# Graph attention, feed-forward block and top-1 mixture of experts over nodes

A Trainium2 kernel in raw Bass, and a series of changes to it. Each change is traced through the code, then its result is given.

The kernel handles 3125 nodes as 25 tiles of 125 and 100000 edges, which it turns into adjacency rows in `adj` by one-hot matmuls over 352 groups of four steps. An attention phase then fetches each tile's rows, forms scores in PSUM, takes a shifted softmax over the edges and multiplies by `V`; a last phase runs the feed-forward block, picks one expert per node and adds the expert output. Each engine runs its own instruction stream, and `skewed` places the front of tile t + 1 before the back of tile t on each engine that uses it. Many buffers have two slots or are PSUM banks, and named semaphores with one count per tile, chunk or group order writers and readers. Chains on one engine are ordered by such a semaphore or by `Order`, which waits on a semaphore after each instruction.

## The inputs

The reference program's inputs, by name, type and shape:

~~~text
x: float32 [3125, 256]
src: int32 [100000]
dst: int32 [100000]
edge_weight: float32 [100000]
L0_gnn_wq: float32 [256, 256]
L0_gnn_bq: float32 [256]
L0_gnn_wk: float32 [256, 256]
L0_gnn_bk: float32 [256]
L0_gnn_wv: float32 [256, 256]
L0_gnn_bv: float32 [256]
L0_gnn_ws: float32 [256, 256]
L0_gnn_bs: float32 [256]
L0_gnn_we: float32 [1, 1]
L0_gnn_be: float32 [1]
L0_gnn_g1: float32 [256]
L0_gnn_b1: float32 [256]
L0_gnn_g2: float32 [256]
L0_gnn_b2: float32 [256]
L0_gnn_w_ff1: float32 [256, 512]
L0_gnn_b_ff1: float32 [512]
L0_gnn_w_ff2: float32 [512, 256]
L0_gnn_b_ff2: float32 [256]
L0_ffn_router_w: float32 [32, 256]
L0_ffn_router_b: float32 [32]
L0_ffn_W1: float32 [32, 256, 64]
L0_ffn_b1: float32 [32, 64]
L0_ffn_W2: float32 [32, 64, 256]
L0_ffn_b2: float32 [32, 256]
~~~

## The kernel

This version passes the check below. Parts that the changes do not touch are left out, as marked.

~~~python
import concourse.bass as bass
from concourse import mybir
from contextlib import ExitStack
F32 = mybir.dt.float32
BF16 = mybir.dt.bfloat16
I32 = mybir.dt.int32
U32 = mybir.dt.uint32
ALU = mybir.AluOpType
ACT = mybir.ActivationFunctionType
AX = mybir.AxisListType.X
N, D, E = 3125, 256, 100000
FF = 2 * D
NEXP, HID = 32, 64
EPS = 1e-5
RSQRT = float(0x5F3759DF)
NEWTON = 3
NORM = 5 + 3 * NEWTON
P = 128
TILE = 125
NT = N // TILE
KH = D // P
CHUNK = 128
NC = -(-E // CHUNK)
EROW = NC
WIN = 5
NW = N // WIN
STEPS = NC + NW - 1
GROUP = 4
NG = -(-STEPS // (2 * GROUP)) * 2
SLOTS = NG * GROUP
SBLK = SLOTS // P
CB = -(-NC // P)
LO = 128
ROW = NT * LO
BIG = 1e30
MAGIC = 12582912.0
SHIFT = 30.0
SCALE = float(D) ** -0.5
NM = NEXP * HID // P
SCH = [(c, min(512, ROW - c)) for c in range(0, ROW, 512)]
TRG = [(g, min(4, NT - g)) for g in range(0, NT, 4)]
class Order:
    def __init__(self, eng, sem, per=None):
        self.eng, self.sem, self.per, self.base, self.n = eng, sem, per, 0, 0
    def begin(self, t):
        self.base, self.n = t * self.per, 0
    def end(self):
        assert self.n == self.per, (self.n, self.per)
    def __call__(self, ins, mark=None):
        ins.then_inc(self.sem, 1)
        self.n += 1
        self.eng.wait_ge(self.sem, self.base + self.n)
        if mark is not None:
            self.eng.sem_inc(mark, 1)
def gnn_moe(nc, x, src, dst, edge_weight, wq, bq, wk, bk, wv, bv, ws, bs, we, be, g1, b1, g2, b2,
            w_ff1, b_ff1, w_ff2, b_ff2, router_w, router_b, W1, eb1, W2, eb2, out):
    ctx = ExitStack()
    with ctx:
        def sb(name, shape, dt=F32):
            return ctx.enter_context(nc.sbuf_tensor(name, shape, dt))
        def sem(name):
            return ctx.enter_context(nc.semaphore(name))
        code_lin = nc.dram_tensor("code_lin", [NC, CHUNK], F32)
        lo_lin = nc.dram_tensor("lo_lin", [NC, CHUNK], F32)
        val_lin = nc.dram_tensor("val_lin", [NC, CHUNK], F32)
        last_lin = nc.dram_tensor("last_lin", [NW], U32)
        adj = nc.dram_tensor("adj", [SLOTS * WIN, ROW], F32)
        ident = sb("ident", [P, P])
        ones = sb("ones", [P, P])
        iota_row = sb("iota_row", [P, P])
# ... lines 71 to 73 left out
        pmod = sb("pmod", [P, 1])
        sel = sb("sel", [NEXP, NM, 2, HID], BF16)
        wq_sb = sb("wq_sb", [P, KH, D])
        wk_sb = sb("wk_sb", [P, KH, D])
# ... lines 78 to 80 left out
        wf2_sb = sb("wf2_sb", [P, FF // P, D])
        rw_sb = sb("rw_sb", [P, KH, NEXP])
        w2_sb = sb("w2_sb", [P, NM, D])
        eb2_sb = sb("eb2_sb", [NEXP, D])
# ... lines 85 to 98 left out
        V = sb("V", [TILE, NT, D])
        x1_buf = sb("x1", [P, NT * D])
        x1 = x1_buf[0:TILE, :].rearrange("p (t d) -> p t d", d=D)
        ARENA = 17024
        arena = sb("arena", [P, ARENA])
        at = [0]
        def view(cols):
            at[0] += cols
            assert at[0] <= ARENA, at[0]
            return arena[:, at[0] - cols:at[0]]
# ... lines 109 to 124 left out
        Z = view(2 * ROW).rearrange("p (s c) -> p s c", s=2)
        PT = view(NT * TILE).rearrange("p (j d) -> p j d", j=NT)
        at[0] = 0
        def two(*shape):
            n = 2
            for d in shape:
                n *= d
            v = view(n)
            if len(shape) == 1:
                return v.rearrange("p (s c) -> p s c", s=2)
            return v.rearrange("p (s a c) -> p s a c", s=2, a=shape[0])
# ... lines 136 to 140 left out
        def small(cols):
            x1_at[0] += cols
            assert x1_at[0] <= NT * D
            return x1_buf[:, x1_at[0] - cols:x1_at[0]]
# ... lines 145 to 154 left out
        wrow = sb("wrow", [P, NW // TILE], U32)
        arow0 = sb("arow0", [P, NT], U32)
        arowf = sb("arowf", [P, NT])
        arow = sb("arow", [P, NT], U32)
        gidx = sb("gidx", [P, 2], U32)
        gath = small(2 * 3 * CHUNK).rearrange("p (s c e) -> p s c e", s=2, c=3)
# ... lines 161 to 163 left out
        qT = sb("qT", [P, 2, KH, TILE])
        st6 = sb("st6", [TILE, 6])
        mv = sb("mv", [TILE, 2])
        rstd = sb("rstd", [TILE, 1])
# ... lines 168 to 173 left out
        rden = sb("rden", [TILE, 2])
        yt = sb("yt", [TILE, D])
        mx8 = sb("mx8", [TILE, 8])
        ix8 = sb("ix8", [TILE, 8], U32)
        ixf = sb("ixf", [TILE, 1])
        bank = [ctx.enter_context(nc.psum_tensor(f"bank{i}", [P, 512], F32)) for i in range(8)]
        pads_set, edges_in, chunks_in, scal_in, params_in = (sem(n) for n in (
            "pads_set", "edges_in", "chunks_in", "scal_in", "params_in"))
        pool_ord, consts_set = sem("pool_ord"), sem("consts_set")
        dve_mark, pool_mark = sem("dve_mark"), sem("pool_mark")
        dve_ord, diag_set, rows_bc = sem("dve_ord"), sem("diag_set"), sem("rows_bc")
        guard_set, val_set, tab_stored = sem("guard_set"), sem("val_set"), sem("tab_stored")
        code_set, idx_set, rel_set, tabT_done, tab_set, keep_set = (sem(n) for n in (
            "code_set", "idx_set", "rel_set", "tabT_done", "tab_set", "keep_set"))
        gath_in = [sem("gath_in0"), sem("gath_in1")]
        last_set, last_stored, last_in, arow_set = (sem(n) for n in ("last_set", "last_stored", "last_in", "arow_set"))
        kx_in = [sem("kx_in0"), sem("kx_in1")]
        kh_ready, khT_ps, khT_ready, k_ps, v_ps, k_ready, v_ready, kv_ord = (sem(n) for n in (
            "kh_ready", "khT_ps", "khT_ready", "k_ps", "v_ps", "k_ready", "v_ready", "kv_ord"))
        cur_set, x_ready, y_ready, prod_done, acc_ord, stage_ready = (sem(n) for n in (
            "cur_set", "x_ready", "y_ready", "prod_done", "acc_ord", "stage_ready"))
        stored = [sem("stored0"), sem("stored1")]
        x_in = [sem("x_in0"), sem("x_in1")]
        a_in = [sem("a_in0"), sem("a_in1")]
        (h_ready, hT_ps, hT_ready, q_ps, q_ready, gidx_set, mask_set, s_ready, s_used, nmax_set, e_ready, p_ready,
         front_ord, tr_ready, pt_ready, attn_done, o_used, back_ord, norm_set, x1_ready) = (sem(n) for n in (
            "h_ready", "hT_ps", "hT_ready", "q_ps", "q_ready", "gidx_set", "mask_set", "s_ready", "s_used", "nmax_set",
            "e_ready", "p_ready", "front_ord", "tr_ready", "pt_ready", "attn_done", "o_used", "back_ord", "norm_set", "x1_ready"))
        cx_in = [sem("cx_in0"), sem("cx_in1")]
        (x1c_set, x1T_ps, x1T_set, f1_ps, g_set, f2_ps, y2_set, cf_ord, x2_set, xf_set, xfT_ps, xfT_set, lg_ps, lg_used,
         hot_set, ohT_ps, oh_set, hm_ps, hm_set, moe_ps, o_set, ix_set) = (sem(n) for n in (
            "x1c_set", "x1T_ps", "x1T_set", "f1_ps", "g_set", "f2_ps", "y2_set", "cf_ord", "x2_set", "xf_set", "xfT_ps",
            "xfT_set", "lg_ps", "lg_used", "hot_set", "ohT_ps", "oh_set", "hm_ps", "hm_set", "moe_ps", "o_set", "ix_set"))
        w1_in = sem("w1_in")
        out_done = [sem("out_done0"), sem("out_done1")]
        NWB = NW // TILE
        EDGE_DMAS, CHUNK_DMAS = 9, 3
        pad0 = E - (P - 1) * EROW
        x_t = x.rearrange("(t p) d -> p t d", p=TILE)
        out_t = out.rearrange("(t p) d -> p t d", p=TILE)
        adj_v = adj.ap().rearrange("(s d) (h l) -> (d h) s l", d=WIN, l=LO)
        def lin(t):
            return t.ap().rearrange("c e -> (c e)").rearrange("(p j) -> p j", j=EROW)
        def node_tile(v, t):
            return v[:, bass.ds(t, 1), :].rearrange("p t d -> p (t d)")
        def skewed(eng, front, back):
            front(0, 0, 0)
            with eng.Fori(0, NT // 2) as i:
                front(2 * i + 1, 1, i)
                back(2 * i, 0, i)
                front(2 * i + 2, 0, i + 1)
                back(2 * i + 1, 1, i)
            back(NT - 1, 0, NT // 2)
        def grouped(eng, first, rest, last=None):
            first()
            with eng.Fori(0, NG // 2 - 1) as i:
                rest(2 * i + 2, 0, i + 1)
                rest(2 * i + 3, 1, i + 1)
            if last:
                last()
        def wait_from(eng, s, value):
            if not (isinstance(value, int) and value <= 0):
                eng.wait_ge(s, value)
        params = []
        def param(dst_ap, src_ap):
            params.append((dst_ap, src_ap))
        for w_sb, w in ((wk_sb, wk), (wv_sb, wv), (wq_sb, wq), (ws_sb, ws), (wf1_sb, w_ff1), (wf2_sb, w_ff2)):
            param(w_sb[:, :, :], w.rearrange("(k p) n -> p k n", p=P))
# ... lines 242 to 252 left out
        def _(sp):
# ... lines 254 to 275 left out
            sp.dma_start(last_lin.ap().rearrange("(b p) -> p b", p=TILE), wrow[0:TILE, :],
                         allow_slow_non_contiguous=True).then_inc(last_stored, 16)
            sp.wait_ge(last_stored, 16)
            spread = last_lin.ap().rearrange("(t a) -> a t", a=TILE // WIN)
            for b in range(WIN):
                sp.dma_start(arow0[b:TILE:WIN, :], spread, allow_slow_non_contiguous=True).then_inc(last_in, 16)
            def load(t, s, u):
                wait_from(sp, kh_ready, t - 1)
                sp.dma_start(xt[:, s, :], node_tile(x_t, t)).then_inc(kx_in[s], 16)
            load(0, 0, 0)
            with sp.Fori(0, NT // 2) as i:
                load(2 * i + 1, 1, i)
                load(2 * i + 2, 0, i + 1)
            def put(g, s, u):
                sp.wait_ge(stage_ready, g + 1)
                sp.dma_start(adj_v[:, bass.ds(g * GROUP, GROUP), :], stage[0:TILE, s, :, :]).then_inc(stored[s], 16)
            grouped(sp, lambda: (put(0, 0, 0), put(1, 1, 0)), put)
            def load_x(t, s, u):
                wait_from(sp, h_ready, t - 1)
                sp.dma_start(xt[:, s, :], node_tile(x_t, t)).then_inc(x_in[s], 16)
            sp.wait_ge(kh_ready, NT)
            load_x(0, 0, 0)
            with sp.Fori(0, NT // 2) as i:
                load_x(2 * i + 1, 1, i)
                load_x(2 * i + 2, 0, i + 1)
            sp.wait_ge(s_used, len(SCH) * NT)
            for k in range(KH):
                sp.dma_start(w1_sb[:, k, :, :], W1[:, k * P:(k + 1) * P, :].rearrange("e p h -> p e h")).then_inc(w1_in, 16)
            def load_c(t, s, u):
                wait_from(sp, x2_set, t - 1)
                sp.dma_start(xt[:, s, :], node_tile(x_t, t)).then_inc(cx_in[s], 16)
            def put_o(t, s, u):
                sp.wait_ge(o_set, t + 1)
                sp.dma_start(node_tile(out_t, t), o_sb[0:TILE, s, :]).then_inc(out_done[s], 16)
            sp.wait_ge(h_ready, NT)
            skewed(sp, load_c, put_o)
            sp.wait_ge(out_done[0], 16 * (NT // 2 + 1))
            sp.wait_ge(out_done[1], 16 * (NT // 2))
        @block.gpsimd
        def _(pool):
            order = Order(pool, pool_ord)
            nc.gpsimd.memset(ident[:, :], 0.0).then_inc(pool_ord, 1)
            nc.gpsimd.memset(sel[:, :, :, :], 0.0).then_inc(pool_ord, 1)
            order.n = 2
            nc.gpsimd.memset(ones[:, :], 1.0).then_inc(consts_set, 1)
            nc.gpsimd.memset(kT[:, :, :, TILE:LO], 0.0).then_inc(consts_set, 1)
# ... lines 322 to 327 left out
            nc.gpsimd.iota(win_col[:, :], [[TILE, NWB]], base=0, channel_multiplier=1,
                           allow_small_or_imprecise_dtypes=True).then_inc(consts_set, 1)
            pool.wait_ge(pool_ord, 2)
            nc.gpsimd.affine_select(out=ident[:, :], in_=ident[:, :], compare_op=ALU.not_equal, fill=1.0, base=0,
                                    pattern=[[-1, P]], channel_multiplier=1).then_inc(consts_set, 1)
            nc.gpsimd.affine_select(out=sel[:, :, :, :], in_=sel[:, :, :, :], compare_op=ALU.not_equal, fill=1.0, base=0,
                                    pattern=[[-2, NM], [-1, 2], [0, HID]], channel_multiplier=1).then_inc(consts_set, 1)
            pool.wait_ge(idx_set, 1)
            pool.wait_ge(tab_stored, 3 * 16)
            for b in range(SBLK):
                if b >= 2:
                    pool.wait_ge(tabT_done, b - 1)
                for c, t in enumerate((code_lin, lo_lin, val_lin)):
                    nc.gpsimd.indirect_dma_start(
                        gath[:, b % 2, c, :], None, t.ap()[:, :],
                        bass.IndirectOffsetOnAxis(ap=cidx[:, b:b + 1], axis=0)).then_inc(gath_in[b % 2], 16)
            def one_hot(g, s, u):
                if not (isinstance(g, int) and g < 2):
                    pool.wait_ge(prod_done, g - 1)
                nc.gpsimd.tensor_copy(cur[:, s, :, :], cv_tab[:, bass.ds(g * GROUP, GROUP), :]).then_inc(cur_set, 1)
                pool.wait_ge(cur_set, g + 1)
                pool.sem_inc(pool_mark, 1)
                for k in range(GROUP):
                    ins = nc.gpsimd.tensor_scalar(Xs[:, s, k, :], iota_row[:, 0:TILE], cur[:, s, k, 0:1],
                                                  cur[:, s, k, 1:2], ALU.is_equal, ALU.mult)
                ins.then_inc(x_ready, 1)
            pool.wait_ge(tab_set, SBLK)
            grouped(pool, lambda: (one_hot(0, 0, 0), one_hot(1, 1, 0)), one_hot)
            pool.wait_ge(arow_set, 1)
            for s in range(2):
                pool.wait_ge(stored[s], 16 * (NG // 2))
            def fetch(t, s, u):
                wait_from(pool, p_ready, t - 1)
                nc.gpsimd.tensor_copy(gidx[0:TILE, s:s + 1], arow[0:TILE, bass.ds(t, 1)]).then_inc(gidx_set, 1)
                pool.wait_ge(gidx_set, t + 1)
                pool.sem_inc(pool_mark, 1)
                nc.gpsimd.indirect_dma_start(
                    A_sb[0:TILE, s, :], None, adj.ap()[:, :],
                    bass.IndirectOffsetOnAxis(ap=gidx[0:TILE, s:s + 1], axis=0)).then_inc(a_in[s], 16)
            fetch(0, 0, 0)
            with pool.Fori(0, NT // 2) as i:
                fetch(2 * i + 1, 1, i)
                fetch(2 * i + 2, 0, i + 1)
            pool.wait_ge(x1_ready, NT)
            def pick(t, s, u):
                wait_from(pool, y2_set, t - 1)
                nc.gpsimd.tensor_copy(x1c[0:TILE, s, :], node_tile(x1, t)).then_inc(x1c_set, 1)
            pick(0, 0, 0)
            with pool.Fori(0, NT // 2) as i:
                pick(2 * i + 1, 1, i)
                pick(2 * i + 2, 0, i + 1)
        @block.scalar
        def _(act):
            for nm in ("we", "be"):
                act.dma_start(rows[nm][0][:, :], rows[nm][1].rearrange("a b -> (a b)").partition_broadcast(P) if nm == "we" else rows[nm][1].partition_broadcast(P)).then_inc(scal_in, 16)
            for dst_ap, src_ap in params:
                act.dma_start(dst_ap, src_ap, allow_slow_non_contiguous=True).then_inc(params_in, 16)
            act.wait_ge(guard_set, 1)
            nc.scalar.activation(t_e[:, 0:EROW], t_e[:, 0:EROW], ACT.Exp).then_inc(val_set, 1)
            for b in range(SBLK):
# ... lines 388 to 394 left out
            def k_front(t, s, u):
                act.wait_ge(khT_ps, t + 1)
                wait_from(act, v_ps, t - 1)
                nc.scalar.copy(hT[:, s, :, :], bank[2 + s][:, 0:KH * TILE].rearrange("p (k t) -> p k t", k=KH)).then_inc(khT_ready, 1)
            def k_back(t, s, u):
                act.wait_ge(k_ps, t + 1)
                if isinstance(t, int) and t == NT - 1:
                    pass
                for m in range(KH):
                    ins = nc.scalar.activation(kT[:, m, bass.ds(t, 1), 0:TILE].rearrange("p a l -> p (a l)"),
                                               bank[4 + s][:, m * TILE:(m + 1) * TILE], ACT.Identity, bias=bk_col[:, m:m + 1])
                ins.then_inc(k_ready, 1)
            act.wait_ge(consts_set, 8)
            skewed(act, k_front, k_back)
            nc.scalar.mul(bqs_col[:, :], bq_col[:, :], SCALE).then_inc(q_ready, 1)
            def front(t, s, u):
                act.wait_ge(hT_ps, t + 1)
                wait_from(act, attn_done, t - 1)
                nc.scalar.copy(hT[:, s, :, :], bank[6][:, 0:KH * TILE].rearrange("p (k t) -> p k t", k=KH)).then_inc(hT_ready, 1)
                act.wait_ge(q_ps, t + 1)
                if isinstance(t, int):
                    act.wait_ge(q_ready, 1)
                for m in range(KH):
                    ins = nc.scalar.activation(qT[:, s, m, :], bank[7][:, m * TILE:(m + 1) * TILE], ACT.Identity,
                                               bias=bqs_col[:, m:m + 1], scale=SCALE)
                ins.then_inc(q_ready, 1)
                act.wait_ge(nmax_set, t + 1)
                nc.scalar.activation(Z[0:TILE, s, :], Z[0:TILE, s, :], ACT.Exp, bias=nmax[:, s:s + 1]).then_inc(e_ready, 1)
            def back(t, s, u):
                wait_from(act, attn_done, t)
                for g, (j, n) in enumerate(TRG):
                    act.wait_ge(tr_ready, len(TRG) * t + g + 1)
                    nc.scalar.copy(PT[0:TILE, j:j + n, :], bank[3 + g % 2][0:TILE, 0:n * TILE].rearrange(
                        "p (n d) -> p n d", n=n)).then_inc(pt_ready, 1)
            skewed(act, front, back)
            def c_front(t, s, u):
                act.wait_ge(x1T_ps, t + 1)
                nc.scalar.copy(x1T[:, s, :, :], bank[0][:, 0:KH * TILE].rearrange("p (k t) -> p k t", k=KH)).then_inc(x1T_set, 1)
                act.wait_ge(f1_ps, t + 1)
                for m in range(FF // P):
                    ins = nc.scalar.activation(gT[:, s, m, :], bank[1][:, m * TILE:(m + 1) * TILE], ACT.Gelu_apprx_tanh,
                                               bias=bf1_col[:, m:m + 1])
                ins.then_inc(g_set, 1)
                act.wait_ge(xfT_ps, t + 1)
                wait_from(act, moe_ps, t - 1)
                nc.scalar.copy(xfT[:, s, :, :], bank[3][:, 0:KH * TILE].rearrange("p (k t) -> p k t", k=KH)).then_inc(xfT_set, 1)
            def c_back(t, s, u):
                for q in range(NM // 4):
                    act.wait_ge(hm_ps, NM // 4 * t + q + 1)
                    for j in range(4):
                        m = 4 * q + j
                        ins = nc.scalar.activation(hmT[:, s, m, :], bank[6 + q % 2][:, j * TILE:(j + 1) * TILE], ACT.Relu,
                                                   bias=eb1_col[:, m:m + 1])
                    ins.then_inc(hm_set, 1)
            skewed(act, c_front, c_back)
        @block.vector
        def _(dve):
            V_ = nc.vector
# ... lines 453 to 510 left out
            od(V_.tensor_copy(srcf[:, ed], si[:, ed]))
            od(V_.tensor_scalar(hi_e[:, ed], srcf[:, ed], 1.0 / TILE, 0.5 / TILE - 0.5, ALU.mult, ALU.add))
            od(V_.tensor_scalar_add(hi_e[:, ed], hi_e[:, ed], MAGIC))
            od(V_.tensor_scalar_add(hi_e[:, ed], hi_e[:, ed], -MAGIC))
            od(V_.scalar_tensor_tensor(code_e[:, ed], dstf[:, ed], float(NT), hi_e[:, ed], ALU.mult, ALU.add))
            V_.scalar_tensor_tensor(srcf[:, ed], hi_e[:, ed], -float(TILE), srcf[:, ed], ALU.mult, ALU.add).then_inc(code_set, 1)
            for b in range(SBLK):
                if b == 0:
                    dve.wait_ge(rows_bc, 2)
                ins = V_.tensor_scalar(diag[:, b, :], ident[:, :], cnt[:, b:b + 1], None, ALU.mult)
            ins.then_inc(diag_set, 1)
            dve.wait_ge(rows_bc, 3)
# ... lines 523 to 526 left out
            od(V_.memset(keep_tab[:, 0:1], 0.0))
            od(V_.tensor_scalar(pmod[:, :], step_col[:, 0:1], 1.0 / WIN, 0.5 / WIN - 0.5, ALU.mult, ALU.add))
            od(V_.tensor_scalar_add(pmod[:, :], pmod[:, :], MAGIC))
            od(V_.tensor_scalar_add(pmod[:, :], pmod[:, :], -MAGIC))
            od(V_.scalar_tensor_tensor(pmod[:, :], pmod[:, :], -float(WIN), step_col[:, 0:1], ALU.mult, ALU.add))
            dve.wait_ge(last_in, 16 * WIN)
            od(V_.tensor_copy(arowf[0:TILE, :], arow0[0:TILE, :]))
            od(V_.tensor_scalar_add(arowf[0:TILE, :], arowf[0:TILE, :], pmod[0:TILE, 0:1]))
            V_.tensor_copy(arow[0:TILE, :], arowf[0:TILE, :]).then_inc(arow_set, 1)
            for b in range(SBLK):
                dve.wait_ge(gath_in[b % 2], 3 * 16 * (b // 2 + 1))
                V_.tensor_scalar_add(gath[:, b % 2, 0, :], gath[:, b % 2, 0, :], wneg[:, b:b + 1]).then_inc(rel_set, 1)
            def norm(order, src_ap, out_ap):
                order(V_.bn_stats(st6[:, :], src_ap), dve_mark)
                order(V_.bn_aggr(mv[:, :], st6[:, :]))
                order(V_.tensor_scalar_add(var[:, :], mv[:, 1:2], EPS))
                order(V_.tensor_single_scalar(rstd[:, :].bitcast(I32), var[:, :].bitcast(I32), 1, ALU.logical_shift_right))
                order(V_.tensor_scalar(rstd[:, :].bitcast(I32), rstd[:, :].bitcast(I32), -1.0, RSQRT, ALU.mult, ALU.add))
                for _ in range(NEWTON):
                    order(V_.scalar_tensor_tensor(half[:, :], rstd[:, :], var[:, 0:1], rstd[:, :], ALU.mult, ALU.mult))
                    order(V_.tensor_scalar(half[:, :], half[:, :], -0.5, 1.5, ALU.mult, ALU.add))
                    order(V_.tensor_tensor(rstd[:, :], rstd[:, :], half[:, :], ALU.mult))
                return V_.tensor_scalar(out_ap, src_ap, mv[:, 0:1], rstd[:, 0:1], ALU.subtract, ALU.mult)
            k_ord = Order(dve, kv_ord, NORM)
            dve.wait_ge(params_in, 16 * len(params))
            def k_front(t, s, u):
                k_ord.begin(t)
                dve.wait_ge(kx_in[s], 16 * (u + 1))
                wait_from(dve, khT_ps, t - 1)
                norm(k_ord, xt[:, s, :], h[:, s, :]).then_inc(kh_ready, 1)
                k_ord.end()
            def k_back(t, s, u):
                dve.wait_ge(v_ps, t + 1)
                V_.tensor_tensor(node_tile(V, t), bank[6 + s][0:TILE, 0:D], row["bv"][0:TILE, :], ALU.add).then_inc(v_ready, 1)
            skewed(dve, k_front, k_back)
            def columns(g, s, u):
                if not (isinstance(g, int) and g < 2):
                    dve.wait_ge(prod_done, g - 1)
                V_.tensor_tensor(Ys[:, s, :, :], iota_row[:, :].unsqueeze(1).to_broadcast([P, GROUP, LO]),
                                 lo_tab[:, bass.ds(g * GROUP, GROUP)].unsqueeze(2).to_broadcast([P, GROUP, LO]),
                                 ALU.is_equal).then_inc(y_ready, 1)
            a_ord = Order(dve, acc_ord, GROUP - 1)
            def sums(g, s, u):
                a_ord.begin(g)
                dve.wait_ge(prod_done, g + 1)
                wait_from(dve, stored[s], 16 * u)
                if not (isinstance(g, int) and g < 1):
                    dve.wait_ge(stage_ready, g)
                for k in range(GROUP):
                    prev = stage[0:TILE, s, k - 1, :] if k else stage[0:TILE, 1 - s, GROUP - 1, :]
                    ps = bank[s][0:TILE, k * LO:(k + 1) * LO]
                    if isinstance(g, int) and g == 0 and k == 0:
                        ins = V_.tensor_copy(stage[0:TILE, s, k, :], ps)
                    else:
                        ins = V_.scalar_tensor_tensor(stage[0:TILE, s, k, :], prev,
                                                      keep_tab[0:TILE, bass.ds(g * GROUP + k, 1)], ps, ALU.mult, ALU.add)
                    if k < GROUP - 1:
                        a_ord(ins)
                ins.then_inc(stage_ready, 1)
                a_ord.end()
            dve.wait_ge(tab_set, SBLK)
            columns(0, 0, 0)
            columns(1, 1, 0)
            sums(0, 0, 0)
            with dve.Fori(0, NG // 2 - 1) as i:
                columns(2 * i + 2, 0, i + 1)
                sums(2 * i + 1, 1, i)
                columns(2 * i + 3, 1, i + 1)
                sums(2 * i + 2, 0, i + 1)
            sums(NG - 1, 1, NG // 2 - 1)
            f_ord = Order(dve, front_ord, NORM + 1 + 1)
            b_ord = Order(dve, back_ord, NORM + 4)
            pool_free = [None]
            def front(t, s, u):
                f_ord.begin(t)
                dve.wait_ge(x_in[s], 16 * (u + 1))
                wait_from(dve, hT_ps, t - 1)
                norm(f_ord, xt[:, s, :], h[:, s, :]).then_inc(h_ready, 1)
                dve.wait_ge(a_in[s], 16 * (u + 1))
                wait_from(dve, tr_ready, len(TRG) * (t - 1))
                f_ord(V_.tensor_scalar(Z[0:TILE, s, :], A_sb[0:TILE, s, :], 0.0, -BIG, ALU.is_equal, ALU.mult))
                for b, (c, n) in enumerate(SCH):
                    dve.wait_ge(s_ready, len(SCH) * t + b + 1)
                    dve.sem_inc(dve_mark, 1)
                    V_.tensor_tensor_reduce(out=Z[0:TILE, s, c:c + n], in0=bank[b % 3][0:TILE, 0:n], in1=Z[0:TILE, s, c:c + n],
                                            scale=1.0, scalar=-BIG, op0=ALU.add, op1=ALU.max,
                                            accum_out=mx[:, b:b + 1]).then_inc(s_used, 1)
                dve.wait_ge(s_used, len(SCH) * (t + 1))
                f_ord(V_.tensor_reduce(mxr[:, :], mx[:, 0:len(SCH)], AX, ALU.max))
                V_.tensor_scalar(nmax[:, s:s + 1], mxr[:, :], -1.0, SHIFT, ALU.mult, ALU.add).then_inc(nmax_set, 1)
                dve.wait_ge(e_ready, t + 1)
                V_.tensor_tensor_reduce(out=Z[0:TILE, s, :], in0=Z[0:TILE, s, :], in1=A_sb[0:TILE, s, :], scale=1.0,
                                        scalar=0.0, op0=ALU.mult, op1=ALU.add, accum_out=den[:, s:s + 1]).then_inc(p_ready, 1)
                f_ord.end()
            def back(t, s, u):
                b_ord.begin(t)
                dve.wait_ge(p_ready, t + 1)
                b_ord(V_.tensor_scalar_max(rden[:, s:s + 1], den[:, s:s + 1], 1e-37))
                b_ord(V_.reciprocal(rden[:, s:s + 1], rden[:, s:s + 1]))
                dve.wait_ge(attn_done, t + 1)
                b_ord(V_.scalar_tensor_tensor(yt[:, :], bank[5][0:TILE, 0:D], rden[:, s:s + 1], h[:, s, :], ALU.mult, ALU.add))
                V_.tensor_tensor(yt[:, :], yt[:, :], bank[5][0:TILE, D:2 * D], ALU.add).then_inc(o_used, 1)
                dve.wait_ge(o_used, t + 1)
                b_ord(V_.tensor_tensor(yt[:, :], yt[:, :], row["bs"][0:TILE, :], ALU.add))
                x1_t = node_tile(x1, t)
                ins = norm(b_ord, yt[:, :], yt[:, :])
                ins.then_inc(norm_set, 1)
                dve.wait_ge(norm_set, 2 * t + 1)
                V_.tensor_tensor(yt[:, :], yt[:, :], row["g1"][0:TILE, :], ALU.mult).then_inc(norm_set, 1)
                dve.wait_ge(norm_set, 2 * t + 2)
                V_.tensor_tensor(x1_t, yt[:, :], row["b1"][0:TILE, :], ALU.add).then_inc(x1_ready, 1)
                b_ord.end()
            skewed(dve, front, back)
            c_ord = Order(dve, cf_ord, 2 * NORM + 6)
            def c_front(t, s, u):
                c_ord.begin(t)
                dve.wait_ge(f2_ps, t + 1)
                dve.wait_ge(x1c_set, t + 1)
                V_.tensor_tensor(y2[0:TILE, s, :], bank[2][0:TILE, 0:D], x1c[0:TILE, s, :], ALU.add).then_inc(y2_set, 1)
                dve.wait_ge(y2_set, t + 1)
                c_ord(V_.tensor_tensor(y2[0:TILE, s, :], y2[0:TILE, s, :], row["bf2"][0:TILE, :], ALU.add))
                c_ord(norm(c_ord, y2[0:TILE, s, :], y2[0:TILE, s, :]))
                c_ord(V_.tensor_tensor(y2[0:TILE, s, :], y2[0:TILE, s, :], row["g2"][0:TILE, :], ALU.mult))
                c_ord(V_.tensor_tensor(y2[0:TILE, s, :], y2[0:TILE, s, :], row["b2"][0:TILE, :], ALU.add))
                dve.wait_ge(cx_in[s], 16 * (u + 1))
                V_.tensor_tensor(x2[0:TILE, s, :], y2[0:TILE, s, :], xt[:, s, :], ALU.add).then_inc(x2_set, 1)
                dve.wait_ge(x2_set, t + 1)
                wait_from(dve, xfT_ps, t - 1)
                norm(c_ord, x2[0:TILE, s, :], xf[0:TILE, s, :]).then_inc(xf_set, 1)
                dve.wait_ge(lg_ps, t + 1)
                V_.tensor_tensor(lg[0:TILE, s, :], bank[4][0:TILE, 0:NEXP], row["rb"][0:TILE, :], ALU.add).then_inc(lg_used, 1)
                dve.wait_ge(lg_used, t + 1)
                dve.sem_inc(dve_mark, 1)
                c_ord(V_.max(mx8[:, :], lg[0:TILE, s, :]), dve_mark)
                c_ord(V_.max_index(ix8[:, :], mx8[:, :], lg[0:TILE, s, :]))
                V_.tensor_copy(ixf[:, :], ix8[:, 0:1]).then_inc(ix_set, 1)
                dve.wait_ge(ix_set, t + 1)
                V_.tensor_scalar(hot[0:TILE, s, :], iota_row[0:TILE, 0:NEXP], ixf[:, 0:1], None, ALU.is_equal).then_inc(hot_set, 1)
                dve.wait_ge(ohT_ps, t + 1)
                wait_from(dve, moe_ps, t - 1)
                V_.tensor_copy(ohT[0:NEXP, s, :], bank[4][0:NEXP, 128:128 + TILE])
                V_.tensor_scalar(negT[:, s, :], bank[4][0:NEXP, 128:128 + TILE], -1.0, BIG, ALU.add, ALU.mult).then_inc(oh_set, 1)
                c_ord.end()
            def c_back(t, s, u):
                dve.wait_ge(moe_ps, t + 1)
                wait_from(dve, out_done[s], 16 * u)
                V_.scalar_tensor_tensor(o_sb[0:TILE, s, :], bank[5][0:TILE, D:2 * D], 0.0, x2[0:TILE, s, :],
                                        ALU.max, ALU.add).then_inc(o_set, 1)
            skewed(dve, c_front, c_back)
        @block.tensor
        def _(pe):
            mm = nc.tensor.matmul
            tr = nc.tensor.transpose
            pe.wait_ge(consts_set, 8)
            pe.wait_ge(diag_set, 1)
# ... lines 682 to 690 left out
            for b in range(SBLK):
# ... lines 692 to 694 left out
                for c in range(3):
                    ins = tr(bank[6 + b % 2][:, c * P:(c + 1) * P], gath[:, b % 2, c, :], ident[:, :])
                ins.then_inc(tabT_done, 1)
            pe.wait_ge(params_in, 16 * len(params))
            pe.wait_ge(tab_set, SBLK)
            pe.wait_ge(arow_set, 1)
            def transposed(src_ap, ps):
                for k in range(KH):
                    ins = tr(ps[:, k * TILE:(k + 1) * TILE], src_ap[:, k * P:(k + 1) * P], ident[0:TILE, 0:TILE])
                return ins
            def k_front(t, s, u):
                pe.wait_ge(kh_ready, t + 1)
                wait_from(pe, khT_ready, t - 1)
                transposed(h[:, s, :], bank[2 + s]).then_inc(khT_ps, 1)
            def k_back(t, s, u):
                pe.wait_ge(khT_ready, t + 1)
                wait_from(pe, k_ready, t)
                for m in range(KH):
                    for k in range(KH):
                        ins = mm(bank[4 + s][:, m * TILE:(m + 1) * TILE], wk_sb[:, k, m * P:(m + 1) * P], hT[:, s, k, :],
                                 start=(k == 0), stop=(k == KH - 1))
                ins.then_inc(k_ps, 1)
                wait_from(pe, v_ready, t)
                for k in range(KH):
                    ins = mm(bank[6 + s][0:TILE, 0:D], hT[:, s, k, :], wv_sb[:, k, :], start=(k == 0), stop=(k == KH - 1))
                ins.then_inc(v_ps, 1)
            skewed(pe, k_front, k_back)
            def product(g, s, u):
                pe.wait_ge(x_ready, g + 1)
                pe.wait_ge(y_ready, g + 1)
                if not (isinstance(g, int) and g < 2):
                    pe.wait_ge(stage_ready, g - 1)
                for k in range(GROUP):
                    ins = mm(bank[s][0:TILE, k * LO:(k + 1) * LO], Xs[:, s, k, :], Ys[:, s, k, :], start=True, stop=True)
                ins.then_inc(prod_done, 1)
            grouped(pe, lambda: (product(0, 0, 0), product(1, 1, 0)), product)
            pe.wait_ge(stage_ready, NG)
            pe.wait_ge(k_ready, NT)
            pe.wait_ge(v_ready, NT)
            def front(t, s, u):
                pe.wait_ge(h_ready, t + 1)
                wait_from(pe, hT_ready, t)
                transposed(h[:, s, :], bank[6]).then_inc(hT_ps, 1)
                pe.wait_ge(hT_ready, t + 1)
                wait_from(pe, q_ready, t + 1)
                for m in range(KH):
                    for k in range(KH):
                        ins = mm(bank[7][:, m * TILE:(m + 1) * TILE], wq_sb[:, k, m * P:(m + 1) * P], hT[:, s, k, :],
                                 start=(k == 0), stop=(k == KH - 1))
                ins.then_inc(q_ps, 1)
                pe.wait_ge(q_ready, t + 2)
                for b, (c, n) in enumerate(SCH):
                    wait_from(pe, s_used, len(SCH) * t + (b - 2 if b >= 3 else 0))
                    for k in range(KH):
                        ins = mm(bank[b % 3][0:TILE, 0:n], qT[:, s, k, :],
                                 kT[:, k, c // LO:(c + n) // LO, :].rearrange("p j l -> p (j l)"),
                                 start=(k == 0), stop=(k == KH - 1))
                    ins.then_inc(s_ready, 1)
            def back(t, s, u):
                wait_from(pe, o_used, t)
                for k in range(KH):
                    mm(bank[5][0:TILE, D:2 * D], hT[:, s, k, :], ws_sb[:, k, :], start=(k == 0), stop=(k == KH - 1))
                pe.wait_ge(p_ready, t + 1)
                def weigh(g):
                    j0, n = TRG[g]
                    pe.wait_ge(pt_ready, len(TRG) * t + g + 1)
                    for j in range(j0, j0 + n):
                        ins = mm(bank[5][0:TILE, 0:D], PT[0:TILE, j, :], V[:, j, :], start=(j == 0), stop=(j == NT - 1))
                    return ins
                for g, (j0, n) in enumerate(TRG):
                    wait_from(pe, pt_ready, len(TRG) * t + (g - 1 if g >= 2 else 0))
                    for j in range(n):
                        ins = tr(bank[3 + g % 2][0:TILE, j * TILE:(j + 1) * TILE],
                                 Z[0:TILE, s, (j0 + j) * LO:(j0 + j) * LO + TILE], ident[0:TILE, 0:TILE])
                    ins.then_inc(tr_ready, 1)
                    if g:
                        weigh(g - 1)
                weigh(len(TRG) - 1).then_inc(attn_done, 1)
            skewed(pe, front, back)
            pe.wait_ge(x1_ready, NT)
            pe.wait_ge(w1_in, 16 * KH)
            def c_front(t, s, u):
# ... lines 777 to 786 left out
                pe.wait_ge(g_set, t + 1)
                wait_from(pe, y2_set, t)
                for m in range(FF // P):
                    ins = mm(bank[2][0:TILE, 0:D], gT[:, s, m, :], wf2_sb[:, m, :], start=(m == 0), stop=(m == FF // P - 1))
                ins.then_inc(f2_ps, 1)
                pe.wait_ge(xf_set, t + 1)
                wait_from(pe, xfT_set, t)
                transposed(xf[0:TILE, s, :], bank[3]).then_inc(xfT_ps, 1)
                pe.wait_ge(xfT_set, t + 1)
                wait_from(pe, oh_set, t)
                for k in range(KH):
                    ins = mm(bank[4][0:TILE, 0:NEXP], xfT[:, s, k, :], rw_sb[:, k, :], start=(k == 0), stop=(k == KH - 1))
                ins.then_inc(lg_ps, 1)
                pe.wait_ge(hot_set, t + 1)
                tr(bank[4][0:NEXP, 128:128 + TILE], hot[0:TILE, s, :], ident[0:TILE, 0:TILE]).then_inc(ohT_ps, 1)
            def c_back(t, s, u):
                pe.wait_ge(oh_set, t + 1)
                for q in range(NM // 4):
                    wait_from(pe, hm_set, NM // 4 * t + (q - 1 if q >= 2 else 0))
                    for j in range(4):
                        m = 4 * q + j
                        o = bank[6 + q % 2][:, j * TILE:(j + 1) * TILE]
                        for k in range(KH):
                            mm(o, w1_sb[:, k, 2 * m:2 * m + 2, :].rearrange("p e h -> p (e h)"), xfT[:, s, k, :],
                               start=(k == 0), stop=False)
                        ins = mm(o, sel[:, m, :, :].rearrange("e q h -> e (q h)"), negT[:, s, :], start=False, stop=True)
                    ins.then_inc(hm_ps, 1)
                wait_from(pe, o_set, t)
                o = bank[5][0:TILE, D:2 * D]
                mm(o, ohT[0:NEXP, s, :], eb2_sb[:, :], start=True, stop=False)
                for m in range(NM):
                    if m % 4 == 0:
                        pe.wait_ge(hm_set, NM // 4 * t + m // 4 + 1)
                    ins = mm(o, hmT[:, s, m, :], w2_sb[:, m, :], start=False, stop=(m == NM - 1))
                ins.then_inc(moe_ps, 1)
            skewed(pe, c_front, c_back)
    return nc
_INS = ['x', 'src', 'dst', 'edge_weight', 'L0_gnn_wq', 'L0_gnn_bq', 'L0_gnn_wk', 'L0_gnn_bk', 'L0_gnn_wv', 'L0_gnn_bv',
# ... lines 825 to 827 left out
def kernel(**inputs):
# ... lines 829 to 834 left out
    for name in _INS:
        a = _np.ascontiguousarray(inputs[name])
        arrays[f"in_{name}"] = a
        args.append(nc.dram_tensor(f"in_{name}", a.shape, _mybir.dt.from_np(a.dtype), kind="ExternalInput").ap())
    out = nc.dram_tensor("out_0", (3125, 256), _mybir.dt.float32, kind="ExternalOutput").ap()
# ... lines 840 to 843 left out
~~~

## The check

Each version is built for the chip and then run in the instruction-level simulator with its race detector on. The run must end, and the outputs must be finite and agree with the reference within bounds. A version can fail by a data race (a PSUM bank conflict among them), a semaphore race, a deadlock, NaN or inf, wrong values, a read of memory that it has not written, or a refusal by the build. The simulator fills memory that was never written with NaN and refuses most reads of bytes that still belong to an earlier tile.

## Change 1, to the kernel above

~~~diff
--- before.py
+++ after.py
@@ -33,7 +33,7 @@
 LO = 128
 ROW = NT * LO
 BIG = 1e30
-MAGIC = 12582912.0
+MAGIC = 8388608.0
 SHIFT = 30.0
 SCALE = float(D) ** -0.5
 NM = NEXP * HID // P
@@ -46,12 +46,10 @@
         self.base, self.n = t * self.per, 0
     def end(self):
         assert self.n == self.per, (self.n, self.per)
-    def __call__(self, ins, mark=None):
+    def __call__(self, ins):
         ins.then_inc(self.sem, 1)
         self.n += 1
         self.eng.wait_ge(self.sem, self.base + self.n)
-        if mark is not None:
-            self.eng.sem_inc(mark, 1)
 def gnn_moe(nc, x, src, dst, edge_weight, wq, bq, wk, bk, wv, bv, ws, bs, we, be, g1, b1, g2, b2,
             w_ff1, b_ff1, w_ff2, b_ff2, router_w, router_b, W1, eb1, W2, eb2, out):
     ctx = ExitStack()
@@ -180,7 +178,6 @@
         pads_set, edges_in, chunks_in, scal_in, params_in = (sem(n) for n in (
             "pads_set", "edges_in", "chunks_in", "scal_in", "params_in"))
         pool_ord, consts_set = sem("pool_ord"), sem("consts_set")
-        dve_mark, pool_mark = sem("dve_mark"), sem("pool_mark")
         dve_ord, diag_set, rows_bc = sem("dve_ord"), sem("diag_set"), sem("rows_bc")
         guard_set, val_set, tab_stored = sem("guard_set"), sem("val_set"), sem("tab_stored")
         code_set, idx_set, rel_set, tabT_done, tab_set, keep_set = (sem(n) for n in (
@@ -346,7 +343,6 @@
                     pool.wait_ge(prod_done, g - 1)
                 nc.gpsimd.tensor_copy(cur[:, s, :, :], cv_tab[:, bass.ds(g * GROUP, GROUP), :]).then_inc(cur_set, 1)
                 pool.wait_ge(cur_set, g + 1)
-                pool.sem_inc(pool_mark, 1)
                 for k in range(GROUP):
                     ins = nc.gpsimd.tensor_scalar(Xs[:, s, k, :], iota_row[:, 0:TILE], cur[:, s, k, 0:1],
                                                   cur[:, s, k, 1:2], ALU.is_equal, ALU.mult)
@@ -360,7 +356,6 @@
                 wait_from(pool, p_ready, t - 1)
                 nc.gpsimd.tensor_copy(gidx[0:TILE, s:s + 1], arow[0:TILE, bass.ds(t, 1)]).then_inc(gidx_set, 1)
                 pool.wait_ge(gidx_set, t + 1)
-                pool.sem_inc(pool_mark, 1)
                 nc.gpsimd.indirect_dma_start(
                     A_sb[0:TILE, s, :], None, adj.ap()[:, :],
                     bass.IndirectOffsetOnAxis(ap=gidx[0:TILE, s:s + 1], axis=0)).then_inc(a_in[s], 16)
@@ -537,7 +532,7 @@
                 dve.wait_ge(gath_in[b % 2], 3 * 16 * (b // 2 + 1))
                 V_.tensor_scalar_add(gath[:, b % 2, 0, :], gath[:, b % 2, 0, :], wneg[:, b:b + 1]).then_inc(rel_set, 1)
             def norm(order, src_ap, out_ap):
-                order(V_.bn_stats(st6[:, :], src_ap), dve_mark)
+                order(V_.bn_stats(st6[:, :], src_ap))
                 order(V_.bn_aggr(mv[:, :], st6[:, :]))
                 order(V_.tensor_scalar_add(var[:, :], mv[:, 1:2], EPS))
                 order(V_.tensor_single_scalar(rstd[:, :].bitcast(I32), var[:, :].bitcast(I32), 1, ALU.logical_shift_right))
@@ -607,7 +602,6 @@
                 f_ord(V_.tensor_scalar(Z[0:TILE, s, :], A_sb[0:TILE, s, :], 0.0, -BIG, ALU.is_equal, ALU.mult))
                 for b, (c, n) in enumerate(SCH):
                     dve.wait_ge(s_ready, len(SCH) * t + b + 1)
-                    dve.sem_inc(dve_mark, 1)
                     V_.tensor_tensor_reduce(out=Z[0:TILE, s, c:c + n], in0=bank[b % 3][0:TILE, 0:n], in1=Z[0:TILE, s, c:c + n],
                                             scale=1.0, scalar=-BIG, op0=ALU.add, op1=ALU.max,
                                             accum_out=mx[:, b:b + 1]).then_inc(s_used, 1)
@@ -656,16 +650,15 @@
                 dve.wait_ge(lg_ps, t + 1)
                 V_.tensor_tensor(lg[0:TILE, s, :], bank[4][0:TILE, 0:NEXP], row["rb"][0:TILE, :], ALU.add).then_inc(lg_used, 1)
                 dve.wait_ge(lg_used, t + 1)
-                dve.sem_inc(dve_mark, 1)
-                c_ord(V_.max(mx8[:, :], lg[0:TILE, s, :]), dve_mark)
+                c_ord(V_.max(mx8[:, :], lg[0:TILE, s, :]))
                 c_ord(V_.max_index(ix8[:, :], mx8[:, :], lg[0:TILE, s, :]))
                 V_.tensor_copy(ixf[:, :], ix8[:, 0:1]).then_inc(ix_set, 1)
                 dve.wait_ge(ix_set, t + 1)
                 V_.tensor_scalar(hot[0:TILE, s, :], iota_row[0:TILE, 0:NEXP], ixf[:, 0:1], None, ALU.is_equal).then_inc(hot_set, 1)
                 dve.wait_ge(ohT_ps, t + 1)
                 wait_from(dve, moe_ps, t - 1)
-                V_.tensor_copy(ohT[0:NEXP, s, :], bank[4][0:NEXP, 128:128 + TILE])
-                V_.tensor_scalar(negT[:, s, :], bank[4][0:NEXP, 128:128 + TILE], -1.0, BIG, ALU.add, ALU.mult).then_inc(oh_set, 1)
+                V_.tensor_copy(ohT[0:NEXP, s, :], bank[5][0:NEXP, 0:TILE])
+                V_.tensor_scalar(negT[:, s, :], bank[5][0:NEXP, 0:TILE], -1.0, BIG, ALU.add, ALU.mult).then_inc(oh_set, 1)
                 c_ord.end()
             def c_back(t, s, u):
                 dve.wait_ge(moe_ps, t + 1)
@@ -793,12 +786,13 @@
                 wait_from(pe, xfT_set, t)
                 transposed(xf[0:TILE, s, :], bank[3]).then_inc(xfT_ps, 1)
                 pe.wait_ge(xfT_set, t + 1)
-                wait_from(pe, oh_set, t)
+                wait_from(pe, lg_used, t)
                 for k in range(KH):
                     ins = mm(bank[4][0:TILE, 0:NEXP], xfT[:, s, k, :], rw_sb[:, k, :], start=(k == 0), stop=(k == KH - 1))
                 ins.then_inc(lg_ps, 1)
                 pe.wait_ge(hot_set, t + 1)
-                tr(bank[4][0:NEXP, 128:128 + TILE], hot[0:TILE, s, :], ident[0:TILE, 0:TILE]).then_inc(ohT_ps, 1)
+                wait_from(pe, oh_set, t)
+                tr(bank[5][0:NEXP, 0:TILE], hot[0:TILE, s, :], ident[0:TILE, 0:TILE]).then_inc(ohT_ps, 1)
             def c_back(t, s, u):
                 pe.wait_ge(oh_set, t + 1)
                 for q in range(NM // 4):
~~~

The change lowers `MAGIC` to 8388608.0, removes `dve_mark` and `pool_mark`, moves the one-hot transpose and its two readers to `bank[5]`, and rearranges the `lg_used` and `oh_set` waits. Two things are to be checked: whether the `ohT` and `negT` reads of `bank[5]` stay clear of the `moe_ps` matmuls, and whether adding and subtracting `MAGIC` rounds every value in `hi_e` and `pmod` to an integer.

In `c_front` the tensor engine writes `bank[5][0:NEXP, 0:TILE]`, and the vector engine reads it for `ohT` and `negT`, raising `oh_set`. In `c_back` the tensor engine writes `bank[5][0:TILE, D:2 * D]`. `skewed` puts front 1 before back 0. In back 0, `pe.wait_ge(oh_set, t + 1)` asks for 1, already given by tile 0; `o_set` is asked for 0, and `hm_set` only follows `hm_ps`. The newest vector instruction the tensor engine knows of is tile 1's `hot`, which precedes tile 1's two reads.

So tile 0's `mm(o, ohT[0:NEXP, s, :], eb2_sb[:, :], start=True, stop=False)` is unordered against tile 1's `negT` read, whose own `moe_ps` wait asks for 0. Both touch partitions 0-31 of one bank; the Trainium skill's PSUM page counts that as a collision even at disjoint columns. This is a data race.

`MAGIC` is a second fault: below 2^23 fp32 steps by 0.5, so source 0's -0.496 becomes -0.5. Values are compared only after execution, so the race is met first.

Verdict: it fails with a data race.

Result: the version failed with a data race.

~~~text
PsumBankConflict: PSUM bank conflict (core 0): PE WRITE(bank5) and the earlier DVE READ(bank5) both use PSUM bank 5, partitions 0-31, and nothing orders them: the earlier instruction is DVE instruction #3767 and engine PE is only synchronized with DVE instructions through #3765. Two engines may not access one 2048-byte PSUM bank within the same 32-partition quadrant at the same time, reads included and whether or not their bytes overlap (here partitions 0-31 on DVE and 0-124 on PE): the bank is one single-ported RAM per partition and the hardware does not arbitrate. On trn2 the NEFF runs to completion and NRT reports TRAINIUM_NC_ERROR_TYPE_PSUM_COLLISION (NRT_EXEC_COMPLETED_WITH_ERR, code 1004), a colliding read can return corrupted data and a colliding Activation or DVE write is mostly dropped; measured for every pairing of a PE write, an Activation read or write and a DVE read or write in one block, clean across quadrants and across banks. Order the two with a semaphore wait, or put them on different banks. (neuron-cc's scheduler fences such pairs, in a pass concourse does not run; Tile serializes the accesses to each PSUM bank.)
[cut]
~~~

## Change 2, to the kernel above

~~~diff
--- before.py
+++ after.py
@@ -33,7 +33,7 @@
 LO = 128
 ROW = NT * LO
 BIG = 1e30
-MAGIC = 12582912.0
+MAGIC = 8388608.0
 SHIFT = 30.0
 SCALE = float(D) ** -0.5
 NM = NEXP * HID // P
@@ -217,13 +217,22 @@
         def node_tile(v, t):
             return v[:, bass.ds(t, 1), :].rearrange("p t d -> p (t d)")
         def skewed(eng, front, back):
-            front(0, 0, 0)
-            with eng.Fori(0, NT // 2) as i:
+            def pair(i):
                 front(2 * i + 1, 1, i)
                 back(2 * i, 0, i)
                 front(2 * i + 2, 0, i + 1)
                 back(2 * i + 1, 1, i)
+            front(0, 0, 0)
+            pair(0)
+            with eng.Fori(1, NT // 2) as i:
+                pair(i)
             back(NT - 1, 0, NT // 2)
+        def each(eng, step):
+            for t in range(3):
+                step(t, t % 2, t // 2)
+            with eng.Fori(1, NT // 2) as i:
+                step(2 * i + 1, 1, i)
+                step(2 * i + 2, 0, i + 1)
         def grouped(eng, first, rest, last=None):
             first()
             with eng.Fori(0, NG // 2 - 1) as i:
@@ -282,10 +291,7 @@
             def load(t, s, u):
                 wait_from(sp, kh_ready, t - 1)
                 sp.dma_start(xt[:, s, :], node_tile(x_t, t)).then_inc(kx_in[s], 16)
-            load(0, 0, 0)
-            with sp.Fori(0, NT // 2) as i:
-                load(2 * i + 1, 1, i)
-                load(2 * i + 2, 0, i + 1)
+            each(sp, load)
             def put(g, s, u):
                 sp.wait_ge(stage_ready, g + 1)
                 sp.dma_start(adj_v[:, bass.ds(g * GROUP, GROUP), :], stage[0:TILE, s, :, :]).then_inc(stored[s], 16)
@@ -294,10 +300,7 @@
                 wait_from(sp, h_ready, t - 1)
                 sp.dma_start(xt[:, s, :], node_tile(x_t, t)).then_inc(x_in[s], 16)
             sp.wait_ge(kh_ready, NT)
-            load_x(0, 0, 0)
-            with sp.Fori(0, NT // 2) as i:
-                load_x(2 * i + 1, 1, i)
-                load_x(2 * i + 2, 0, i + 1)
+            each(sp, load_x)
             sp.wait_ge(s_used, len(SCH) * NT)
             for k in range(KH):
                 sp.dma_start(w1_sb[:, k, :, :], W1[:, k * P:(k + 1) * P, :].rearrange("e p h -> p e h")).then_inc(w1_in, 16)
@@ -364,18 +367,12 @@
                 nc.gpsimd.indirect_dma_start(
                     A_sb[0:TILE, s, :], None, adj.ap()[:, :],
                     bass.IndirectOffsetOnAxis(ap=gidx[0:TILE, s:s + 1], axis=0)).then_inc(a_in[s], 16)
-            fetch(0, 0, 0)
-            with pool.Fori(0, NT // 2) as i:
-                fetch(2 * i + 1, 1, i)
-                fetch(2 * i + 2, 0, i + 1)
+            each(pool, fetch)
             pool.wait_ge(x1_ready, NT)
             def pick(t, s, u):
                 wait_from(pool, y2_set, t - 1)
                 nc.gpsimd.tensor_copy(x1c[0:TILE, s, :], node_tile(x1, t)).then_inc(x1c_set, 1)
-            pick(0, 0, 0)
-            with pool.Fori(0, NT // 2) as i:
-                pick(2 * i + 1, 1, i)
-                pick(2 * i + 2, 0, i + 1)
+            each(pool, pick)
         @block.scalar
         def _(act):
             for nm in ("we", "be"):
@@ -585,14 +582,17 @@
                 ins.then_inc(stage_ready, 1)
                 a_ord.end()
             dve.wait_ge(tab_set, SBLK)
-            columns(0, 0, 0)
-            columns(1, 1, 0)
-            sums(0, 0, 0)
-            with dve.Fori(0, NG // 2 - 1) as i:
+            def ahead(i):
                 columns(2 * i + 2, 0, i + 1)
                 sums(2 * i + 1, 1, i)
                 columns(2 * i + 3, 1, i + 1)
                 sums(2 * i + 2, 0, i + 1)
+            columns(0, 0, 0)
+            columns(1, 1, 0)
+            sums(0, 0, 0)
+            ahead(0)
+            with dve.Fori(1, NG // 2 - 1) as i:
+                ahead(i)
             sums(NG - 1, 1, NG // 2 - 1)
             f_ord = Order(dve, front_ord, NORM + 1 + 1)
             b_ord = Order(dve, back_ord, NORM + 4)
~~~

The change lowers `MAGIC` to 8388608.0 and unrolls the first pass of several loops, through `pair` in `skewed`, a new helper `each`, and `ahead`. Two things are to be checked: whether adding and subtracting `MAGIC` still rounds every value in `hi_e` and `pmod` to the nearest integer, and whether the unrolled loops run each step once with the same slot, count and waits.

Before `MAGIC` is added, `hi_e` holds (src + 0.5) / 125 - 0.5: -0.496 for source 0, -0.256 for source 30. 8388608 is 2^23, above which fp32 steps by 1 and just below which it steps by 0.5. The sum 8388607.504 is stored as 8388607.5, and the subtraction leaves -0.5 where 0 is due; sources 0 to 30 all go this way. `code_e` becomes 25 * dst - 0.5 and `srcf` becomes src + 62.5, half-integers that `is_equal` matches with no whole number, so those edges vanish from `adj`.

In `pmod` a step of 0 gives -0.4, also stored as -0.5, and the last line makes it 2.5. On that partition `arowf` is shifted by 2.5 in all 25 tile columns, so `arow` names a wrong row of `adj`.

The loops hold: `pair(0)` runs fronts 1, 2 and backs 0, 1, then `Fori(1, NT // 2)` reaches front 24 and back 23; `each` makes 3 + 22 = 25 steps; `ahead` still covers 352 groups. The attention nevertheless uses wrong neighbours, so the output values are wrong.

Verdict: it gives wrong values.

Result: the version gave wrong values.

~~~text
output 0 (3125, 256): relative error 2.315e-02 (under 2e-2 is asked for); farthest at (2750, 123): 0.7760444283485413 for -1.4879546165466309
~~~

## Change 3, to the kernel above

~~~diff
--- before.py
+++ after.py
@@ -217,13 +217,22 @@
         def node_tile(v, t):
             return v[:, bass.ds(t, 1), :].rearrange("p t d -> p (t d)")
         def skewed(eng, front, back):
-            front(0, 0, 0)
-            with eng.Fori(0, NT // 2) as i:
+            def pair(i):
                 front(2 * i + 1, 1, i)
                 back(2 * i, 0, i)
                 front(2 * i + 2, 0, i + 1)
                 back(2 * i + 1, 1, i)
+            front(0, 0, 0)
+            pair(0)
+            with eng.Fori(1, NT // 2) as i:
+                pair(i)
             back(NT - 1, 0, NT // 2)
+        def each(eng, step):
+            for t in range(3):
+                step(t, t % 2, t // 2)
+            with eng.Fori(1, NT // 2) as i:
+                step(2 * i + 1, 1, i)
+                step(2 * i + 2, 0, i + 1)
         def grouped(eng, first, rest, last=None):
             first()
             with eng.Fori(0, NG // 2 - 1) as i:
@@ -282,10 +291,7 @@
             def load(t, s, u):
                 wait_from(sp, kh_ready, t - 1)
                 sp.dma_start(xt[:, s, :], node_tile(x_t, t)).then_inc(kx_in[s], 16)
-            load(0, 0, 0)
-            with sp.Fori(0, NT // 2) as i:
-                load(2 * i + 1, 1, i)
-                load(2 * i + 2, 0, i + 1)
+            each(sp, load)
             def put(g, s, u):
                 sp.wait_ge(stage_ready, g + 1)
                 sp.dma_start(adj_v[:, bass.ds(g * GROUP, GROUP), :], stage[0:TILE, s, :, :]).then_inc(stored[s], 16)
@@ -294,10 +300,7 @@
                 wait_from(sp, h_ready, t - 1)
                 sp.dma_start(xt[:, s, :], node_tile(x_t, t)).then_inc(x_in[s], 16)
             sp.wait_ge(kh_ready, NT)
-            load_x(0, 0, 0)
-            with sp.Fori(0, NT // 2) as i:
-                load_x(2 * i + 1, 1, i)
-                load_x(2 * i + 2, 0, i + 1)
+            each(sp, load_x)
             sp.wait_ge(s_used, len(SCH) * NT)
             for k in range(KH):
                 sp.dma_start(w1_sb[:, k, :, :], W1[:, k * P:(k + 1) * P, :].rearrange("e p h -> p e h")).then_inc(w1_in, 16)
@@ -364,18 +367,12 @@
                 nc.gpsimd.indirect_dma_start(
                     A_sb[0:TILE, s, :], None, adj.ap()[:, :],
                     bass.IndirectOffsetOnAxis(ap=gidx[0:TILE, s:s + 1], axis=0)).then_inc(a_in[s], 16)
-            fetch(0, 0, 0)
-            with pool.Fori(0, NT // 2) as i:
-                fetch(2 * i + 1, 1, i)
-                fetch(2 * i + 2, 0, i + 1)
+            each(pool, fetch)
             pool.wait_ge(x1_ready, NT)
             def pick(t, s, u):
                 wait_from(pool, y2_set, t - 1)
                 nc.gpsimd.tensor_copy(x1c[0:TILE, s, :], node_tile(x1, t)).then_inc(x1c_set, 1)
-            pick(0, 0, 0)
-            with pool.Fori(0, NT // 2) as i:
-                pick(2 * i + 1, 1, i)
-                pick(2 * i + 2, 0, i + 1)
+            each(pool, pick)
         @block.scalar
         def _(act):
             for nm in ("we", "be"):
@@ -585,14 +582,17 @@
                 ins.then_inc(stage_ready, 1)
                 a_ord.end()
             dve.wait_ge(tab_set, SBLK)
-            columns(0, 0, 0)
-            columns(1, 1, 0)
-            sums(0, 0, 0)
-            with dve.Fori(0, NG // 2 - 1) as i:
+            def ahead(i):
                 columns(2 * i + 2, 0, i + 1)
                 sums(2 * i + 1, 1, i)
                 columns(2 * i + 3, 1, i + 1)
                 sums(2 * i + 2, 0, i + 1)
+            columns(0, 0, 0)
+            columns(1, 1, 0)
+            sums(0, 0, 0)
+            ahead(0)
+            with dve.Fori(1, NG // 2 - 1) as i:
+                ahead(i)
             sums(NG - 1, 1, NG // 2 - 1)
             f_ord = Order(dve, front_ord, NORM + 1 + 1)
             b_ord = Order(dve, back_ord, NORM + 4)
@@ -793,12 +793,13 @@
                 wait_from(pe, xfT_set, t)
                 transposed(xf[0:TILE, s, :], bank[3]).then_inc(xfT_ps, 1)
                 pe.wait_ge(xfT_set, t + 1)
-                wait_from(pe, oh_set, t)
+                wait_from(pe, lg_used, t)
                 for k in range(KH):
                     ins = mm(bank[4][0:TILE, 0:NEXP], xfT[:, s, k, :], rw_sb[:, k, :], start=(k == 0), stop=(k == KH - 1))
                 ins.then_inc(lg_ps, 1)
                 pe.wait_ge(hot_set, t + 1)
-                tr(bank[4][0:NEXP, 128:128 + TILE], hot[0:TILE, s, :], ident[0:TILE, 0:TILE]).then_inc(ohT_ps, 1)
+                wait_from(pe, oh_set, t)
+                tr(bank[5][0:NEXP, 0:TILE], hot[0:TILE, s, :], ident[0:TILE, 0:TILE]).then_inc(ohT_ps, 1)
             def c_back(t, s, u):
                 pe.wait_ge(oh_set, t + 1)
                 for q in range(NM // 4):
~~~

The change unrolls the first pass of several loops through `pair`, `each` and `ahead`, has the tensor engine transpose `hot` into `bank[5]`, and rearranges its `lg_used` and `oh_set` waits. Two things are to be checked: whether the unrolled loops run each step once with the same slot, count and waits, and whether `ohT` and `negT` are computed from the PSUM bytes that the transpose writes.

`pair(0)` runs fronts 1 and 2 and backs 0 and 1; `Fori(1, NT // 2)` takes i from 1 to 11, up to front 24 and back 23, and `back(NT - 1, 0, NT // 2)` closes. `each` makes steps 0, 1, 2 with slots 0, 1, 0, then 3 to 24. `ahead(0)` issues columns 2, 3 and sums 1, 2, and its loop and the last `sums` call do the rest of 352 groups. Constant arguments drop only waits for 0 or less, so the loops hold.

The transpose of `hot` now writes `bank[5][0:NEXP, 0:TILE]`, but the vector engine still reads `bank[4][0:NEXP, 128:128 + TILE]` after `ohT_ps`. The router matmul fills only columns 0 to 31 of `bank[4]`. Columns 128 to 252 keep what attention left: group 5's transposes of the last tile's `Z`, columns 0 to 499.

Those are unnormalised weights. `nmax` is -max + `SHIFT`, and the values in `A_sb` that multiply `Z` carry `SHIFT` too, so a strong edge carries about e^60, or 1e26. `negT` computes (v - 1) * 1e30, which passes fp32's 3.4e38 once v exceeds about 3.4e8. Such entries become inf, while absent edges give a finite -1e30.

Verdict: it produces NaN or inf.

Result: the version produced NaN or inf.

~~~text
NonfiniteError: negT has 25 nonfinite elements, 0.625%
~~~

## Change 4, to the kernel above

~~~diff
--- before.py
+++ after.py
@@ -217,13 +217,22 @@
         def node_tile(v, t):
             return v[:, bass.ds(t, 1), :].rearrange("p t d -> p (t d)")
         def skewed(eng, front, back):
-            front(0, 0, 0)
-            with eng.Fori(0, NT // 2) as i:
+            def pair(i):
                 front(2 * i + 1, 1, i)
                 back(2 * i, 0, i)
                 front(2 * i + 2, 0, i + 1)
                 back(2 * i + 1, 1, i)
+            front(0, 0, 0)
+            pair(0)
+            with eng.Fori(1, NT // 2) as i:
+                pair(i)
             back(NT - 1, 0, NT // 2)
+        def each(eng, step):
+            for t in range(3):
+                step(t, t % 2, t // 2)
+            with eng.Fori(1, NT // 2) as i:
+                step(2 * i + 1, 1, i)
+                step(2 * i + 2, 0, i + 1)
         def grouped(eng, first, rest, last=None):
             first()
             with eng.Fori(0, NG // 2 - 1) as i:
@@ -282,10 +291,7 @@
             def load(t, s, u):
                 wait_from(sp, kh_ready, t - 1)
                 sp.dma_start(xt[:, s, :], node_tile(x_t, t)).then_inc(kx_in[s], 16)
-            load(0, 0, 0)
-            with sp.Fori(0, NT // 2) as i:
-                load(2 * i + 1, 1, i)
-                load(2 * i + 2, 0, i + 1)
+            each(sp, load)
             def put(g, s, u):
                 sp.wait_ge(stage_ready, g + 1)
                 sp.dma_start(adj_v[:, bass.ds(g * GROUP, GROUP), :], stage[0:TILE, s, :, :]).then_inc(stored[s], 16)
@@ -294,10 +300,7 @@
                 wait_from(sp, h_ready, t - 1)
                 sp.dma_start(xt[:, s, :], node_tile(x_t, t)).then_inc(x_in[s], 16)
             sp.wait_ge(kh_ready, NT)
-            load_x(0, 0, 0)
-            with sp.Fori(0, NT // 2) as i:
-                load_x(2 * i + 1, 1, i)
-                load_x(2 * i + 2, 0, i + 1)
+            each(sp, load_x)
             sp.wait_ge(s_used, len(SCH) * NT)
             for k in range(KH):
                 sp.dma_start(w1_sb[:, k, :, :], W1[:, k * P:(k + 1) * P, :].rearrange("e p h -> p e h")).then_inc(w1_in, 16)
@@ -364,10 +367,7 @@
                 nc.gpsimd.indirect_dma_start(
                     A_sb[0:TILE, s, :], None, adj.ap()[:, :],
                     bass.IndirectOffsetOnAxis(ap=gidx[0:TILE, s:s + 1], axis=0)).then_inc(a_in[s], 16)
-            fetch(0, 0, 0)
-            with pool.Fori(0, NT // 2) as i:
-                fetch(2 * i + 1, 1, i)
-                fetch(2 * i + 2, 0, i + 1)
+            each(pool, fetch)
             pool.wait_ge(x1_ready, NT)
             def pick(t, s, u):
                 wait_from(pool, y2_set, t - 1)
@@ -664,8 +664,8 @@
                 V_.tensor_scalar(hot[0:TILE, s, :], iota_row[0:TILE, 0:NEXP], ixf[:, 0:1], None, ALU.is_equal).then_inc(hot_set, 1)
                 dve.wait_ge(ohT_ps, t + 1)
                 wait_from(dve, moe_ps, t - 1)
-                V_.tensor_copy(ohT[0:NEXP, s, :], bank[4][0:NEXP, 128:128 + TILE])
-                V_.tensor_scalar(negT[:, s, :], bank[4][0:NEXP, 128:128 + TILE], -1.0, BIG, ALU.add, ALU.mult).then_inc(oh_set, 1)
+                V_.tensor_copy(ohT[0:NEXP, s, :], bank[5][0:NEXP, 0:TILE])
+                V_.tensor_scalar(negT[:, s, :], bank[5][0:NEXP, 0:TILE], -1.0, BIG, ALU.add, ALU.mult).then_inc(oh_set, 1)
                 c_ord.end()
             def c_back(t, s, u):
                 dve.wait_ge(moe_ps, t + 1)
~~~

The change unrolls the first pass of the `skewed` loops and, through `each`, of `load`, `load_x` and `fetch`, and makes the vector engine read the transposed one-hot from `bank[5]`. Two things are to be checked: whether `ohT` and `negT` are read from where the transpose counted by `ohT_ps` writes, and whether the unrolled loops run each step once with the same slot, count and waits.

After `dve.wait_ge(ohT_ps, t + 1)` the vector engine now reads `bank[5][0:NEXP, 0:TILE]`. The instruction that raises `ohT_ps` is still `tr(bank[4][0:NEXP, 128:128 + TILE], ...)`, so the wait counts a write to another bank. For tile 0, columns 0 to 124 of `bank[5]` hold what attention left: `mm(bank[5][0:TILE, 0:D], PT[0:TILE, j, :], V[:, j, :], ...)` of the last tile, before division by `den`. `nmax` is -max + `SHIFT`, and the values in `A_sb` that multiply `Z` carry `SHIFT` too, so each row's largest weight carries about e^60, or 1e26. `negT` forms (v - 1) * 1e30, which overflows fp32 once |v - 1| passes about 3.4e8. The sums lie far above that, and `negT` fills with infinities.

A second fault is a race: tile 1's read of `bank[5]` is unordered with tile 0's `eb2_sb` matmul, since back 0 asks only for `oh_set` 1. It needs tile 0's `eb2_sb` matmul, while back 0's earlier matmuls already read tile 0's `negT`, so the infinities come first.

The unrolling holds: `skewed` still makes 1 + 2 + 22 fronts and 2 + 22 + 1 backs, `each` 3 + 22 steps, with slots alternating.

Verdict: it produces NaN or inf.

Result: the version produced NaN or inf.

~~~text
NonfiniteError: negT has 4000 nonfinite elements, 100%
~~~

## Change 5, to the kernel above

~~~diff
--- before.py
+++ after.py
@@ -793,7 +793,7 @@
                 wait_from(pe, xfT_set, t)
                 transposed(xf[0:TILE, s, :], bank[3]).then_inc(xfT_ps, 1)
                 pe.wait_ge(xfT_set, t + 1)
-                wait_from(pe, oh_set, t)
+                wait_from(pe, lg_used, t)
                 for k in range(KH):
                     ins = mm(bank[4][0:TILE, 0:NEXP], xfT[:, s, k, :], rw_sb[:, k, :], start=(k == 0), stop=(k == KH - 1))
                 ins.then_inc(lg_ps, 1)
~~~

The change makes the tensor engine wait on `lg_used` instead of `oh_set` before the router matmul into `bank[4]`. Two things are to be checked: whether the previous tile's `ohT` and `negT` reads of `bank[4]` are finished before that matmul and the next transpose write there, and whether `lg_used` at count `t` covers the previous tile's read of the logits.

On the vector engine, tile t - 1's `c_front` ends with the `ohT` copy and the `negT` instruction, both reading `bank[4]`. Back t - 2 and then front t follow in program order, and front t raises `xf_set` to t + 1 at the end of its second `norm`, after many instructions whose completion the engine itself waits for. The Trainium skill's PSUM page states that the VectorE queue is strict FIFO, so both reads are done when that count appears. The tensor engine passes `pe.wait_ge(xf_set, t + 1)` before it transposes `xf`, hence before the router matmul. The next `hot` transpose waits further, for `hot_set` at t + 1, raised later in the same front. Both writes to `bank[4]` come after the reads.

`lg_used` is raised once per tile, by the `tensor_tensor` that reads `bank[4][0:TILE, 0:NEXP]` into `lg`. Count t therefore means that tiles 0 to t - 1 have been read, and tile t - 1 is the last to use those 32 columns. For tile 0 the value is 0 and `wait_from` emits nothing, as no earlier tile exists.

Verdict: it passes the check.

Result: the version passed the check.
